# A change to a kernel

A Trainium2 kernel in raw Bass for eight cores. Each change is traced through the code before it is run; then its result is given, and at the end why.

## The inputs

From the reference program:

~~~python
kernel_name = 'mk_macaron_d2_jaxref_r8_b60e42'
~~~

The reference program's inputs, by name, type and shape, before any split over the cores:

~~~text
L0_attn_x: float32 [16, 256, 128]
L0_attn_w_qkv: float32 [6, 128, 384]
L0_attn_w_out: float32 [6, 128, 128]
L0_attn_b_out: float32 [6, 128]
L0_attn_gamma: float32 [6, 128]
L0_attn_beta: float32 [6, 128]
L0_ffn_gate_w: float32 [8, 128]
L0_ffn_w_gate: float32 [8, 64, 128]
L0_ffn_w_up: float32 [8, 64, 128]
L0_ffn_w_down: float32 [8, 128, 64]
L1_attn_W_in: float32 [128, 512]
L1_attn_conv_k: float32 [4, 1, 256]
L1_attn_conv_b: float32 [256]
L1_attn_W_xproj: float32 [256, 48]
L1_attn_W_dt: float32 [16, 256]
L1_attn_b_dt: float32 [256]
L1_attn_A_log: float32 [256, 16]
L1_attn_D: float32 [256]
L1_attn_W_out: float32 [256, 128]
L1_ffn_wqkv: float32 [2, 128, 1536]
L1_ffn_q_scale: float32 [2, 64]
L1_ffn_k_scale: float32 [2, 64]
L1_ffn_wo: float32 [2, 512, 128]
L1_ffn_ln_g: float32 [2, 128]
L1_ffn_ln_b: float32 [2, 128]
L1_ffn_w1: float32 [2, 128, 682]
L1_ffn_b1: float32 [2, 682]
L1_ffn_w2: float32 [2, 341, 128]
L1_ffn_b2: float32 [2, 128]
~~~

## The kernel

This version passes the check below. Parts that the changes do not touch are left out, as marked.

~~~python
from contextlib import ExitStack
import numpy as np
import concourse.bass as bass
from concourse import mybir
FP32 = mybir.dt.float32
BF16 = mybir.dt.bfloat16
ALU = mybir.AluOpType
ACT = mybir.ActivationFunctionType
AX = mybir.AxisListType
P = 128
CORES = 8
BATCH, SEQ_LEN, DIM = 16, 256, 128
SEQS = BATCH // CORES
# ... lines 14 to 16 left out
WARM = {
    "moe_start": 10, "moe_gate": 4, "moe_scaled": 5, "lin_start": 15, "lin_layer": 9,
    "loc_begin": {8: 4, 12: 13, 13: 2, 16: 15, 17: 1}, "loc_normed1": 5, "tail_normed": 8, "tail_up": 3,
    "tail_out": 1, "ssm_out": 11, "ssm_end": 2, "ssm_first": {0: 5, 9: 4, 10: 1, 12: 13},
# ... lines 21 to 32 left out
    def sem(self, name):
        kind = name.split("_")[0]
        if kind not in self.sems:
            self.sems[kind], self.sem_stacks[kind] = {}, self.stack.enter_context(ExitStack())
        if name not in self.sems[kind]:
            self.sems[kind][name] = self.sem_stacks[kind].enter_context(self.nc.semaphore(name))
        return self.sems[kind][name]
# ... lines 40 to 61 left out
def place_packs(k, groups, mem=None):
    for g in groups:
        k.packs[g] = k.sbuf(f"pack_{g}", list(k.dram[f"pack_{g}"].shape), FP32, mem)
        at = 0
        for n in PACKS[g]:
            shape = k.shapes[n]
            size = int(np.prod(shape[1:]))
# ... lines 69 to 72 left out
            k.const[n] = view
            at += size
def place(k):
    nc = k.nc
    k.psum = k.stack.enter_context(nc.psum_tensor("psum", [P, 8, 512], FP32))
# ... lines 78 to 81 left out
    k.ssm_pick = k.sbuf("ssm_pick", [P, 2 * SSM_STATE, P], BF16)
# ... lines 83 to 87 left out
    k.const = {}
    k.packs = {}
    place_packs(k, ("first", "loc", "ssm"))
    k.ident, k.loc_wa, k.loc_wf = k.const["ident"], k.const["loc_wa"], k.const["loc_wf"]
# ... lines 92 to 108 left out
def prepare_tables(k, pool, piece, pieces):
    nc, T, layers = k.nc, SEQ_LEN // P, k.shapes["loc_wa"][1]
    if piece == 0:
        pool.wait_ge(k.pack_loaded["loc"], 16)
    if piece < layers:
        for tab, const, by in ((k.rot_cos, "loc_cos", "loc_scale"), (k.rot_sin, "loc_sin", "loc_scale_swapped")):
            nc.gpsimd.tensor_tensor(tab[:, T * piece:T * (piece + 1)], k.const[const],
                                    k.const[by][:, piece:piece + 1].broadcast_to([P, T, 2, HEAD_DIM]), ALU.mult)
    if piece == 1:
# ... lines 118 to 123 stand in the diff
        nc.gpsimd.tensor_copy(k.ssm_pick[:, rows, :], k.const["ssm_pick"][:, rows].unsqueeze(2).broadcast_to([P, size, P]))
def keep_warm(k, pe, out, times):
    for _ in range(times):
        k.nc.tensor.matmul(out[:, 0:P], k.ident[:], k.ident[:], start=True, stop=True)
def settle(eng, sem, value):
    eng.wait_ge(sem, value)
    eng.nop(nofuse=True)
class NormBuffers:
    def __init__(self, k, name, kind, tiles, mem):
# ... lines 133 to 143 left out
        last = k.nc.vector.bn_stats(b.stats[:, j, :], tile(j))
    last.then_inc(b.stats_done, 1)
def norm_mean(k, dve, b, t):
    settle(dve, b.stats_done, t + 1)
    for j in range(b.tiles):
        last = k.nc.vector.bn_aggr(b.mv[:, j, :], b.stats[:, j, :])
    last.then_inc(b.mean_done, 1)
    dve.wait_ge(b.mean_done, t + 1)
    k.nc.vector.tensor_scalar(b.var_eps[:], b.mv[:, :, 1], EPS, None, ALU.add).then_inc(b.var_ready, 1)
# ... lines 153 to 155 left out
def norm_apply(k, dve, b, t, out, tile, done):
    dve.wait_ge(b.rstd_ready, t + 1)
    for j in range(b.tiles):
        last = k.nc.vector.tensor_scalar(out(j), tile(j), b.mv[:, j, 0:1], b.rstd[:, j:j + 1],
                                         ALU.subtract, ALU.mult)
    last.then_inc(*done)
def moe_stage(k, name, opening=False, follow=None):
    nc, psum, x = k.nc, k.psum, k.x
    wg, wu, wd = k.const["moe_wg"], k.const["moe_wu"], k.const["moe_wd"]
    gate_w, sel, rank = k.const["moe_gate"], k.moe_sel, k.const["moe_rank"]
    GT = 2
    GROUPS = TILES // GT
    W = GT * P
    C = MOE_CHUNKS
    with ExitStack() as mem:
        def sb(n, shape, dtype=FP32):
            return k.sbuf(f"{name}_{n}", shape, dtype, mem)
# ... lines 173 to 177 left out
        hT = sb("hT", [P, 2, W])
# ... lines 179 to 195 left out
        hT_ready = k.sem("moe_hT_ready")
# ... lines 197 to 210 left out
        def bank(u): return psum[:, 3 + u, 0:W]
        def onehot_bank(u): return psum[0:EXPERTS, 3 + u, W:2 * W]
        def gate_ps(s): return psum[:, 5 + s, 0:W]
        def up_ps(s): return psum[:, 5 + s, W:2 * W]
        MASK = psum[:, 7, 0:W]
        def tiles(ap, t):
            return ap[:, bass.ts(t, GT), :]
        def transpose_h(pe, t, u):
            pe.wait_ge(h_ready, t + 1)
            for j in range(GT):
                last = nc.tensor.transpose(bank(u)[:, j * P:(j + 1) * P], h[:, u, j, :], k.ident[:])
            last.then_inc(hT_in_psum, 1)
        def gate(pe, t, u):
            pe.wait_ge(hT_ready, t + 1)
            for j in range(GT):
                last = nc.tensor.matmul(bank(u)[:, j * EXPERTS:(j + 1) * EXPERTS],
                                        hT[:, u, j * P:(j + 1) * P], gate_w[:], start=True, stop=True)
            last.then_inc(logits_ready, 1)
        def transpose_scaled(pe, t, u):
            pe.wait_ge(hs_ready, t + 1)
            for j in range(GT):
                nc.tensor.transpose(bank(u)[:, j * P:(j + 1) * P], hs[:, u, j, :], k.ident[:])
# ... lines 233 to 246 left out
        def down(pe, t, u, c):
            pe.wait_ge(hid_ready, C * t + c + 1)
            for j in range(GT):
                last = nc.tensor.matmul(bank(u)[:, j * P:(j + 1) * P], hid[:, c % 2, j * P:(j + 1) * P],
# ... lines 251 to 254 left out
        def row_statistics(dve, t, u):
# ... lines 256 to 263 left out
            nc.vector.tensor_scalar(var_eps[:, u, :], mv[:, u, :, 1], EPS, None, ALU.add).then_inc(var_ready, 1)
        def normalize(dve, t, u):
            dve.wait_ge(rstd_ready, t + 1)
            for j in range(GT):
                last = nc.vector.tensor_scalar(h[:, u, j, :], x[:, bass.ts(GT * t + j, 1), :], mv[:, u, j, 0:1],
                                               rstd[:, u, j:j + 1], ALU.subtract, ALU.mult)
            last.then_inc(h_ready, 1)
        def choose(dve, t, u):
            dve.wait_ge(logits_ready, t + 1)
            logits = bank(u)[:, 0:GT * EXPERTS].rearrange("p (j e) -> p j e", e=EXPERTS)
            nc.vector.tensor_reduce(top[:, u, :], logits, AX.X, ALU.max).then_inc(top_ready, 1)
            dve.wait_ge(top_ready, t + 1)
            nc.vector.tensor_tensor(is_top[:, u], logits,
                                    top[:, u, :].unsqueeze(2).broadcast_to([P, GT, EXPERTS]),
                                    ALU.is_equal).then_inc(front[u], 1)
            dve.wait_ge(front[u], 3)
            nc.vector.tensor_tensor(ranked[:, u], is_top[:, u], rank[:], ALU.mult).then_inc(front[u], 1)
# ... lines 281 to 283 left out
            nc.vector.tensor_tensor(onehot[:, u], ranked[:, u],
                                    first[:, u, :].unsqueeze(2).broadcast_to([P, GT, EXPERTS]), ALU.is_equal)
            dve.wait_ge(tanh_ready, t + 1)
            nc.vector.tensor_scalar(rw[:, u, :], tanh[:, u, :], 0.5, 0.5, ALU.mult, ALU.add).then_inc(front[u], 1)
            dve.wait_ge(front[u], 6)
            for j in range(GT):
                last = nc.vector.tensor_scalar(hs[:, u, j, :], h[:, u, j, :], rw[:, u, j:j + 1], None, ALU.mult)
            last.then_inc(hs_ready, 1)
        def hidden(dve, t, u, c):
            s = c % 2
            dve.wait_ge(silu_ready, C * t + c + 1)
            nc.vector.tensor_tensor(su[:, s, :], silu[:, s, :], up_ps(s), ALU.mult).then_inc(su_ready, 1)
            dve.wait_ge(su_ready, C * t + c + 1)
            dve.wait_ge(mask_in_psum, C * t + c + 1)
            nc.vector.tensor_tensor(hid[:, s, :], su[:, s, :], MASK, ALU.mult).then_inc(hid_ready, 1)
        def add_result(dve, t, u):
            dve.wait_ge(out_ready, t + 1)
            nc.vector.scalar_tensor_tensor(tiles(x, t), bank(u).rearrange("p (j f) -> p j f", f=DIM), 0.5,
                                           tiles(x, t), ALU.mult, ALU.add).then_inc(x_done, 1)
        def copy_hT(act, t, u):
            act.wait_ge(hT_in_psum, t + 1)
            nc.scalar.activation(hT[:, u, :], bank(u), ACT.Copy).then_inc(hT_ready, 1)
# ... lines 306 to 308 left out
        def copy_hsT(act, t, u):
            act.wait_ge(hsT_in_psum, t + 1)
            nc.scalar.activation(hsT[:, u, :], bank(u), ACT.Copy)
            nc.scalar.activation(maskT[:, u, :], onehot_bank(u), ACT.Copy).then_inc(hsT_ready, 1)
        def silu_gate(act, t, c):
            act.wait_ge(up_done, C * t + c + 1)
            nc.scalar.activation(silu[:, c % 2, :], gate_ps(c % 2), ACT.Silu).then_inc(silu_ready, 1)
# ... lines 316 to 328 left out
        with nc.Block() as block:
            @block.tensor
            def _(pe):
                if opening:
                    pe.wait_ge(k.pack_loaded["first"], 16)
                keep_warm(k, pe, MASK, WARM["moe_start"])
                for t in range(GROUPS):
                    transpose_h(pe, t, t)
                keep_warm(k, pe, MASK, WARM["moe_gate"])
                for t in range(GROUPS):
                    gate(pe, t, t)
                keep_warm(k, pe, MASK, WARM["moe_scaled"])
# ... lines 341 to 354 left out
                if follow:
                    for n in REST:
                        keep_warm(k, pe, MASK, WARM["loc_begin"].get(n, 0))
                        follow.pe(pe, n)
            @block.vector
            def _(dve):
# ... lines 361 to 364 left out
                if opening:
                    dve.wait_ge(k.pack_loaded["first"], 16)
                    nc.vector.tensor_copy(k.moe_sel[:], k.const["moe_sel"]).then_inc(k.sel_ready, 1)
# ... lines 368 to 409 left out
def linear_attention_stage(k, name="lin"):
    nc, psum, x, y = k.nc, k.psum, k.x, k.y
    T = SEQ_LEN // P
    gamma, beta, bias = k.const["lin_gamma"], k.const["lin_beta"], k.const["lin_bias"]
    LAYERS = k.shapes["lin_w"][1]
    with ExitStack() as mem:
        def sb(n, shape):
            return k.sbuf(f"{name}_{n}", shape, FP32, mem)
        h = sb("h", [P, SEQS, T, DIM])
        hT = sb("hT", [P, SEQS, SEQ_LEN])
# ... lines 420 to 430 left out
        def sem(n):
            return k.sem(f"{name}_{n}")
        y_ready, h_ready, bias_added = sem("y_ready"), sem("h_ready"), sem("bias_added")
        hT_in_psum, hT_ready = sem("hT_in_psum"), sem("hT_ready")
# ... lines 435 to 441 left out
        def W_q(l): return k.const["lin_w"][:, l, 0:DIM]
        def W_k(l): return k.const["lin_w"][:, l, DIM:2 * DIM]
        def W_v(l): return k.const["lin_w"][:, l, 2 * DIM:3 * DIM]
        def W_out(l): return k.const["lin_w"][:, l, 3 * DIM:4 * DIM]
        def part(s, bank, at, n): return psum[:, 4 * s + bank, at:at + n]
# ... lines 447 to 464 left out
        def project_q(pe, l, s):
            pe.wait_ge(hT_ready, unit(l, s) + 1)
            nc.tensor.matmul(q_ps(s), W_q(l), hT[:, s, :], start=True, stop=True).then_inc(q_in_psum, 1)
        def project_k(pe, l, s):
            for j in range(T):
                last = nc.tensor.matmul(k_ps(s)[:, tile(j)], hT[:, s, tile(j)], W_k(l), start=True, stop=True)
            last.then_inc(k_in_psum, 1)
        def project_v(pe, l, s):
            nc.tensor.matmul(v_ps(s), W_v(l), hT[:, s, :], start=True, stop=True).then_inc(v_in_psum, 1)
# ... lines 474 to 512 left out
        def scale_q(dve, l, s):
            dve.wait_ge(expq_in_psum, unit(l, s) + 1)
            dve.wait_ge(inv_k_ready, unit(l, s) + 1)
            for j in range(T):
                last = nc.vector.tensor_scalar(expq[:, s, j, :], expq_ps(s)[:, tile(j)], inv_k[:, s, j:j + 1], None, ALU.mult)
            last.then_inc(expq_ready, 1)
        def scale_M(dve, l, s):
            dve.wait_ge(MT_in_psum, unit(l, s) + 1)
            dve.wait_ge(inv_q_ready, unit(l, s) + 1)
            nc.vector.tensor_scalar(MT[:, s, :], MT_ps(s), inv_q[:, s, :], None, ALU.mult).then_inc(MT_ready, 1)
        def add_out(dve, l, s):
# ... lines 524 to 526 left out
            nc.vector.tensor_tensor(rows, out_ps(s).rearrange("p (j f) -> p j f", f=DIM), rows, ALU.add).then_inc(y_ready, 1)
        def copy_hT(act, l, s):
            act.wait_ge(hT_in_psum, unit(l, s) + 1)
            nc.scalar.activation(hT[:, s, :], hT_ps(s), ACT.Identity, bias=beta[:, l:l + 1], scale=gamma[:, l:l + 1])\
              .then_inc(hT_ready, 1)
        def exp_q(act, l, s):
            act.wait_ge(max_q_ready, unit(l, s) + 1)
            nc.scalar.activation(expq_T[:, s, :], q_ps(s), ACT.Exp, bias=neg_max_q[:, s, :], accum_out=sum_q[:, s, :])\
              .then_inc(exp_q_ready, 1)
        def exp_k(act, l, s):
            act.wait_ge(max_k_ready, unit(l, s) + 1)
            for j in range(T):
                last = nc.scalar.activation(expk[:, s, j, :], k_ps(s)[:, tile(j)], ACT.Exp, bias=neg_max_k[:, s, j:j + 1],
                                            accum_out=sum_k[:, s, j:j + 1])
            last.then_inc(exp_k_ready, 1)
        def copy_vT(act, l, s):
            act.wait_ge(v_in_psum, unit(l, s) + 1)
            nc.scalar.activation(vT[:, s, :], v_ps(s), ACT.Copy).then_inc(vT_ready, 1)
        def copy_G(act, l, s):
            act.wait_ge(G_in_psum, unit(l, s) + 1)
            nc.scalar.activation(G[:, s, :], G_ps(s), ACT.Copy).then_inc(G_ready, 1)
        def add_bias(pool, l, s):
            settle(pool, h_ready, unit(l, s) + 1)
            rows = y[:, rows_of(s), :]
            nc.gpsimd.tensor_tensor(rows, rows, bias[:, l:l + 1, :].broadcast_to([P, T, DIM]), ALU.add).then_inc(bias_added, 1)
        with nc.Block() as block:
            @block.tensor
            def _(pe):
                keep_warm(k, pe, hT_ps(0), WARM["lin_start"])
                for l in range(LAYERS):
                    keep_warm(k, pe, hT_ps(0), WARM["lin_layer"])
# ... lines 558 to 574 left out
            def _(dve):
# ... lines 576 to 605 left out
                for s in range(SEQS):
                    dve.wait_ge(y_ready, unit(LAYERS, s) + 1)
                    nc.vector.tensor_tensor(x[:, rows_of(s), :], x[:, rows_of(s), :], y[:, rows_of(s), :], ALU.add)
# ... lines 609 to 631 left out
SSM_INNER, SSM_STATE, SSM_RANK, SSM_TAPS = 256, 16, 16, 4
def state_space(k, name, mem):
    nc, psum, x = k.nc, k.psum, k.x
    GT = SEQ_LEN // P
    GROUPS = TILES // GT
    W = GT * P
    GS = W // SEQ_LEN
    C = SSM_INNER // P
    N = SSM_STATE
    PAD = SSM_TAPS - 1
    DEPTH = 4
# ... lines 643 to 657 stand in the diff
    high = sb("high", [P, W], BF16)
    rest = sb("rest", [P, W])
    dt_low = sb("dt_low", [SSM_RANK, W])
    soft = sb("soft", [P, C, W])
    soft_pos = sb("soft_pos", [P, C, W])
    dt = sb("dt", [P, 2, C, W])
    dtu = sb("dtu", [P, 2, C, W])
    norm = NormBuffers(k, f"{name}_norm", f"{name}_norm", GT, mem)
    A_exp_ready = k.sem(f"{name}_A_exp_ready")
    A_ready = k.sem(f"{name}_A_ready")
    starts_zero = k.sem(f"{name}_starts_zero")
    padding_zero = k.sem(f"{name}_padding_zero")
    h_ready = k.sem(f"{name}_h_ready")
# ... lines 671 to 679 stand in the diff
    bc_ready = k.sem(f"{name}_bc_ready")
    low_ready = k.sem(f"{name}_low_ready")
    dt_in_psum = k.sem(f"{name}_dt_in_psum")
    soft_steps = k.sem(f"{name}_soft_steps")
    soft_ready = k.sem(f"{name}_soft_ready")
    dt_ready = k.sem(f"{name}_dt_ready")
    dtu_ready = k.sem(f"{name}_dtu_ready")
    b_in_psum = k.sem(f"{name}_b_in_psum")
    c_in_psum = k.sem(f"{name}_c_in_psum")
    decay_ready = k.sem(f"{name}_decay_ready")
    c_ready = k.sem(f"{name}_c_ready")
    drive_ready = k.sem(f"{name}_drive_ready")
    state_ready = k.sem(f"{name}_state_ready")
    read_ready = k.sem(f"{name}_read_ready")
    y_added = k.sem(f"{name}_y_added")
    y_left = k.sem(f"{name}_y_left")
    gated_ready = k.sem(f"{name}_gated_ready")
# ... lines 697 to 702 stand in the diff
    WARM_BANK = psum[:, 3, :]
    LEFT_AT = 8
    def drive_of(t, n):
        return DRIVE_BANK if t + 1 < GROUPS or n < LEFT_AT else drive[:, n % 2]
    def y_bank(c): return psum[:, 7, c * W:(c + 1) * W]
    def out_bank(t): return FA if t + 1 < GROUPS else b_bank(0)
    def ahead(t, u, nxt, m):
        return (t, u, m) if m < N else (nxt, 1 - u, m - N)
    def pe_front(pe, n, t, u):
        if n == 3:
            pe.wait_ge(h_ready, t + 1)
            for j in range(GT):
                last = nc.tensor.transpose(FB[:, j * P:(j + 1) * P], h[:, j, :], k.ident[:])
            last.then_inc(hT_in_psum, 1)
# ... lines 717 to 731 stand in the diff
        if n == 10:
            pe.wait_ge(bc_ready, t + 1)
            pe.wait_ge(low_ready, t + 1)
            for c, bank in enumerate((FA, FB)):
                last = nc.tensor.matmul(bank, w_dt[:, c * P:(c + 1) * P], dt_low[:], start=True, stop=True)
            last.then_inc(dt_in_psum, 1)
    def b_rows(u, n):
        nc.tensor.matmul(b_bank(n), pick[:, n, :], bc[:, u, :], start=True, stop=True).then_inc(b_in_psum, 1)
    def c_rows(u, n):
        nc.tensor.matmul(C_BANK, pick[:, N + n, :], bc[:, u, :], start=True, stop=True).then_inc(c_in_psum, 1)
    def pe_rows_ahead(pe, t, u, nxt, n):
        g, v, m = ahead(t, u, nxt, n + 2)
# ... lines 744 to 748 left out
        g, v, m = ahead(t, u, nxt, n + 1)
# ... lines 750 to 763 left out
            for c in range(C):
                last = nc.tensor.matmul(out_bank(t)[:, j * P:(j + 1) * P], gated[:, c, j * P:(j + 1) * P],
                                        w_out[:, c, :], start=(c == 0), stop=(c == C - 1))
        last.then_inc(out_in_psum, 1)
    def pe_first(pe):
        pe.wait_ge(bc_ready, 1)
        b_rows(0, 0)
        b_rows(0, 1)
        c_rows(0, 0)
# ... lines 773 to 778 stand in the diff
                accumulate(pe, t, n - LAG, prev)
            elif prev is not None:
                accumulate(pe, prev, N + n - LAG, None)
            if n == OUT_AT and prev is not None:
                pe_out(pe, prev)
            if nxt is not None:
                pe_front(pe, n, nxt, 1 - u)
            else:
                if n == LEFT_AT:
                    pe.wait_ge(state_ready, DEPTH + N * t + LEFT_AT)
                follow.pe(pe, n)
    def dve_front(dve, n, t, u):
        def tile(j): return x[:, bass.ts(GT * t + j, 1), :]
        if n == 2:
            norm_statistics(k, dve, norm, t, tile)
# ... lines 794 to 812 stand in the diff
            dve.wait_ge(split_steps, 3 * t + 1)
            nc.vector.tensor_tensor(rest[64:P, :], FA[64:P, :], high[64:P, :], ALU.subtract).then_inc(split_steps, 1)
            dve.wait_ge(split_steps, 3 * t + 2)
            nc.vector.tensor_copy(high[96:P, :], rest[96:P, :]).then_inc(split_steps, 1)
            nc.vector.tensor_copy(bc[64:96, u, :], rest[64:96, :])
            dve.wait_ge(split_steps, 3 * t + 3)
            nc.vector.tensor_tensor(bc[96:P, u, :], rest[96:P, :], high[96:P, :], ALU.subtract).then_inc(bc_ready, 1)
        if n == 13:
            dve.wait_ge(soft_ready, t + 1)
            nc.vector.tensor_tensor(dt[:, u], soft[:], soft_pos[:], ALU.add).then_inc(dt_ready, 1)
            dve.wait_ge(dt_ready, t + 1)
            nc.vector.tensor_tensor(dtu[:, u], dt[:, u], u_act[:, u], ALU.mult).then_inc(dtu_ready, 1)
    def dve_gate(dve, t, u):
        dve.wait_ge(y_added, DEPTH + N * (t + 1))
        for c in range(C):
            last = nc.vector.scalar_tensor_tensor(gated[:, c, :], u_act[:, u, c, :], skip[:, c:c + 1],
                                                  y_bank(c), ALU.mult, ALU.add)
        last.then_inc(y_left, 1)
    def pool_gate(pool, t, u):
        settle(pool, y_left, t + 1)
        nc.gpsimd.tensor_tensor(gated[:], gated[:], z_act[:, u], ALU.mult).then_inc(gated_ready, 1)
    def dve_out(dve, t):
        dve.wait_ge(out_in_psum, t + 1)
        group = x[:, bass.ts(t, GT), :]
        nc.vector.tensor_tensor(group, out_bank(t).rearrange("p (j f) -> p j f", f=DIM), group, ALU.add).then_inc(x_done, 1)
    def dve_drive(dve, t, u, n):
# ... lines 839 to 843 left out
        nc.vector.tensor_tensor(drive_of(t, n), dtu[:, u],
                                psum[:, 4 + n % 2:5 + n % 2, 0:W].broadcast_to([P, C, W]), ALU.mult).then_inc(drive_ready, 1)
    def dve_scan(dve, t, n):
# ... lines 847 to 850 left out
        nc.vector.tensor_tensor_scan(state[:, n % DEPTH].rearrange("p c w -> p (c w)"),
                                     decay[:, n % DEPTH].rearrange("p s l -> p (s l)"),
                                     drive_of(t, n).rearrange("p c w -> p (c w)"), 0.0, ALU.mult, ALU.add)\
          .then_inc(state_ready, 1)
    def dve_work(dve, t, u, nxt, prev, follow):
        for n in range(N):
            dve_scan(dve, t, n)
            g, v, m = ahead(t, u, nxt, n + 1)
# ... lines 859 to 863 left out
                if n == OUT_AT + 1:
                    dve_out(dve, prev)
            if nxt is not None:
                dve_front(dve, n, nxt, 1 - u)
            else:
                if n == OUT_AT + 2:
                    settle(dve, x_done, 1)
                follow.dve(dve, n)
# ... lines 872 to 891 stand in the diff
            nc.scalar.activation(bc[0:64, u, :], FA[0:64, :], ACT.Copy).then_inc(low_ready, 1)
        if n == 12:
            act.wait_ge(dt_in_psum, t + 1)
            for c, bank in enumerate((FA, FB)):
                nc.scalar.activation(soft_pos[:, c, :], bank, ACT.Relu, bias=b_dt[:, c:c + 1])
                last = nc.scalar.activation(soft[:, c, :], bank, ACT.Abs, bias=b_dt[:, c:c + 1])
            last.then_inc(soft_steps, 1)
            act.wait_ge(soft_steps, 2 * t + 1)
            nc.scalar.activation(soft[:], soft[:], ACT.Exp, scale=-1.0).then_inc(soft_steps, 1)
            act.wait_ge(soft_steps, 2 * t + 2)
            nc.scalar.activation(soft[:], soft[:], ACT.Ln, bias=1.0).then_inc(soft_ready, 1)
    def act_decay(act, t, u, n):
# ... lines 904 to 906 left out
        for c in range(C):
            last = nc.scalar.activation(decay[:, n % DEPTH, GS * c:GS * (c + 1), 1:SEQ_LEN],
# ... lines 909 to 911 left out
    def act_work(act, t, u, nxt, prev, follow):
        for n in range(N):
            act.wait_ge(c_in_psum, N * t + n + 1)
            act.wait_ge(read_ready, N * t + n + 1)
            nc.scalar.activation(c_row[:, n % DEPTH, :], C_BANK, ACT.Copy).then_inc(c_ready, 1)
            g, v, m = ahead(t, u, nxt, n + 1)
            if g is not None:
                act_decay(act, g, v, m)
            if nxt is not None:
                act_front(act, n, nxt, 1 - u)
# ... lines 922 to 926 left out
    def pool_work(pool, t, u, nxt, prev, follow):
        for n in range(N):
# ... lines 929 to 932 left out
            nc.gpsimd.tensor_tensor(read[:, s], state[:, s],
                                    c_row[:, s:s + 1, :].broadcast_to([P, C, W]), ALU.mult).then_inc(read_ready, 1)
            if n == GATE_AT and prev is not None:
                pool_gate(pool, prev, 1 - u)
            if nxt is not None:
                pool_front(pool, n, nxt, 1 - u)
            else:
                follow.pool(pool, n)
# ... lines 941 to 947 stand in the diff
        for t in range(GROUPS):
            yield t, t % 2, t + 1 if t + 1 < GROUPS else None, t - 1 if t > 0 else None
    def main(follow):
        nonlocal decay, drive, state, c_row, read, gated
        with ExitStack() as work:
            def sb(n, shape):
                return k.sbuf(f"{name}_{n}", shape, FP32, work)
            decay = sb("decay", [P, DEPTH, C * GS, SEQ_LEN])
# ... lines 956 to 960 left out
            with nc.Block() as block:
                @block.tensor
                def _(pe):
# ... lines 964 to 970 left out
                    keep_warm(k, pe, C_BANK, WARM["ssm_out"])
                    pe_out(pe, GROUPS - 1)
                    keep_warm(k, pe, C_BANK, WARM["ssm_end"])
# ... lines 974 to 1012 left out
def local_attention(k, name, mem):
    nc, psum, x, y = k.nc, k.psum, k.x, k.y
    T = SEQ_LEN // P
# ... lines 1016 to 1020 left out
    C = HID_CHUNKS
    mask, ident_bf = k.loc_mask, k.loc_ident
    shift, carry = k.const["loc_shift"], k.const["loc_carry"]
    ln_g, ln_b, b1, b2 = (k.const[f"loc_{n}"] for n in ("lng", "lnb", "b1", "b2"))
# ... lines 1025 to 1029 left out
    def sb(n, shape, dtype=FP32):
        return k.sbuf(f"{name}_{n}", shape, dtype, mem)
    hT = sb("hT", [P, SEQS, SEQ_LEN])
# ... lines 1033 to 1042 left out
    def sem(n):
        return k.sem(f"loc_{n}")
    edge_zero, x_done = sem("edge_zero"), sem("x_done")
    y_for_attn, y_for_ffn = sem("y_for_attn"), sem("y_for_ffn")
    hT_in_psum, hT_ready = sem("hT_in_psum"), sem("hT_ready")
# ... lines 1048 to 1063 left out
    HT = psum[:, 3, 0:SEQ_LEN]
    def qk_bank(j, b): return psum[:, 2 * j + b, :]
    def v_bank(j): return psum[:, j, :]
    def qkT_bank(j, b): return psum[:, (2 + b, b)[j], :]
    def score_bank(a): return psum[:, 4 + a, :]
    def o_bank(half): return psum[:, 4 + 2 * half, :]
    ATTN = psum[:, 5, 0:SEQ_LEN]
    def f_half(s, bank, half): return psum[:, 4 * s + bank, half * SEQ_LEN:(half + 1) * SEQ_LEN]
# ... lines 1072 to 1086 left out
    def project(pe, l, s, j, b):
        pe.wait_ge(hT_ready, 2 * (unit(l, s) + 1))
        nc.tensor.matmul(qk_bank(j, b), hT[:, s, j * P:(j + 1) * P], w_qkv(l)[:, b * INNER:(b + 1) * INNER],
                         start=True, stop=True).then_inc(qk_in_psum[b], 1)
    def project_v(pe, l, s, j):
        pe.wait_ge((by_sin_ready[0], square_ready[1])[j], T * unit(l, s) + 1)
        nc.tensor.matmul(v_bank(j), hT[:, s, j * P:(j + 1) * P], w_qkv(l)[:, QK:QK + INNER], start=True, stop=True)\
# ... lines 1094 to 1105 left out
    def scores(pe, l, s, half):
# ... lines 1107 to 1119 left out
        W = WINDOW
# ... lines 1121 to 1187 left out
    def table(tab, l, j, b, cols):
        return tab[:, T * l + j, b:b + 1, cols].broadcast_to([P, HEADS, cols.stop - cols.start])
    def rotate(dve, l, s, j, b):
# ... lines 1191 to 1196 left out
        nc.vector.tensor_tensor(by_head(qk[:, j, b * INNER:(b + 1) * INNER]), raw,
                                table(rot_cos, l, j, b, slice(0, HEAD_DIM)), ALU.mult)
        nc.vector.tensor_tensor(out[:, :, lo], raw[:, :, hi], table(rot_sin, l, j, b, lo), ALU.mult)
        nc.vector.tensor_tensor(out[:, :, hi], raw[:, :, lo], table(rot_sin, l, j, b, hi), ALU.mult)\
# ... lines 1201 to 1203 left out
    def head_squares(dve, l, s, j, b):
        i = T * unit(l, s) + j
        dve.wait_ge(square_ready[b], i + 1)
        nc.vector.tensor_reduce(ss[:, s, j, of(b)], by_head(square[:, j, b * INNER:(b + 1) * INNER]), AX.X, ALU.add)\
          .then_inc(ss_ready[b], 1)
    def unit_norm(dve, l, s, j, b):
# ... lines 1210 to 1213 left out
        nc.vector.scalar_tensor_tensor(half, inv_norm[:, s, j, of(b)].unsqueeze(2).broadcast_to([P, HEADS, HEAD_DIM]),
                                       INV_NORM_MAX, half, ALU.min, ALU.mult).then_inc(rot_ready[b], 1)
# ... lines 1216 to 1221 left out
    def divide(dve, l, s, a):
# ... lines 1223 to 1226 left out
        nc.vector.tensor_tensor(by_row(prob[:, a]), by_row(prob[:, a]),
                                inv_total[:, a, :].unsqueeze(2).broadcast_to([P, STEPS, P]),
                                ALU.mult).then_inc(prob_ready, 1)
    def add_attention(dve, l, s):
        dve.wait_ge(attn_in_psum, unit(l, s) + 1)
        rows = y[:, rows_of(s), :]
        nc.vector.tensor_tensor(rows, ATTN.rearrange("p (j f) -> p j f", f=DIM), rows, ALU.add).then_inc(y_for_ffn, 1)
    def ffn_statistics(dve, l, s):
# ... lines 1235 to 1245 left out
        nc.vector.tensor_scalar(f_var[:, s, :], f_mv[:, s, :, 1], EPS, None, ALU.add).then_inc(f_var_ready, 1)
    def ffn_normalize(dve, l, s):
        dve.wait_ge(f_rstd_ready, unit(l, s) + 1)
        for j in range(T):
            for h, src in ((0, y[:, T * s + j, 0:DIM // 2]), (1, shifted_ps(s)[:, j, :])):
                last = nc.vector.tensor_scalar(fh[:, s, j, h * DIM // 2:(h + 1) * DIM // 2], src, f_mv[:, s, j, 0:1],
                                               f_rstd[:, s, j:j + 1], ALU.subtract, ALU.mult)
        last.then_inc(fh_ready, 1)
    def ffn_affine(dve, l, s):
        dve.wait_ge(fhT_in_psum, unit(l, s) + 1)
        nc.vector.tensor_scalar(fhT[:, s, :], f_half(s, 1, 0), ln_g[:, l:l + 1], ln_b[:, l:l + 1],
                                ALU.mult, ALU.add).then_inc(fhT_ready, 1)
    def hidden(dve, l, s, c):
        dve.wait_ge(gelu_ready, C * unit(l, s) + c + 1)
        nc.vector.scalar_tensor_tensor(hid[:, s, c, :], a_ps(s, c), b1[:, 2 * C * l + c:2 * C * l + c + 1],
                                       gelu[:, s, c, :], ALU.add, ALU.mult).then_inc(hid_ready, 1)
    def add_ffn(dve, l, s):
# ... lines 1263 to 1265 left out
        nc.vector.tensor_tensor(rows, f_half(s, 0, 1).rearrange("p (j f) -> p j f", f=DIM), rows,
                                ALU.add).then_inc(y_for_attn, 1)
    def shifted_copy(dst, src, done):
        H = DIM // 2
        nc.scalar.activation(dst[0:H, :], src[0:H, :], ACT.Copy).then_inc(done, 1)
        nc.scalar.activation(dst[H:DIM, 1:SEQ_LEN], src[H:DIM, 0:SEQ_LEN - 1], ACT.Copy).then_inc(done, 1)
    def copy_hT(act, l, s):
        act.wait_ge(hT_in_psum, unit(l, s) + 1)
        shifted_copy(hT[:, s, :], HT, hT_ready)
# ... lines 1275 to 1278 left out
    def copy_v(act, l, s, j):
        act.wait_ge(v_in_psum, T * unit(l, s) + j + 1)
        half = slice(WINDOW, P) if j == 0 else slice(0, WINDOW)
        nc.scalar.activation(v_mid[half, s, :], v_bank(j)[half, :], ACT.Copy)
        nc.scalar.activation(v[:, s, j, :], v_bank(j), ACT.Copy).then_inc(v_ready, 1)
    def copy_qkT(act, l, s, j, b):
        act.wait_ge(qkT_in_psum[b], T * unit(l, s) + j + 1)
        nc.scalar.activation((qT, kT)[b][:, s, :, j * P:(j + 1) * P],
                             qkT_bank(j, b).rearrange("p (c n) -> p c n", n=P), ACT.Copy).then_inc(qkT_ready[b], 1)
    def exponential(act, l, s, a):
        act.wait_ge(top_ready, STEPS * unit(l, s) + a + 1)
        for g in range(STEPS):
            cols = slice(g * P, (g + 1) * P)
            last = nc.scalar.activation(prob[:, a, cols], score_bank(a)[:, cols], ACT.Exp,
                                        bias=neg_top[:, a, g:g + 1], accum_out=total[:, a, g:g + 1])
        last.then_inc(exp_ready, 1)
    def copy_prob_T(act, l, s, a):
        act.wait_ge(prob_T_in_psum, STEPS * unit(l, s) + a + 1)
        nc.scalar.activation(prob_T[:, a, :], score_bank(a), ACT.Copy).then_inc(prob_T_ready, 1)
    def copy_oT(act, l, s, half):
        act.wait_ge(oT_in_psum, 2 * unit(l, s) + half + 1)
        after(act, attn_in_psum, unit(l, s))
        nc.scalar.activation(oT[:, HALF * half:HALF * (half + 1), :],
                             o_bank(half).rearrange("p (c n) -> p c n", n=SEQ_LEN), ACT.Copy).then_inc(oT_ready, 1)
    def gate(act, l, s, c):
        act.wait_ge(up_done, C * unit(l, s) + c + 1)
        i = 2 * C * l + C + c
        nc.scalar.activation(gelu[:, s, c, :], g_ps(s, c), ACT.Gelu, bias=b1[:, i:i + 1]).then_inc(gelu_ready, 1)
    def add_sin(pool, l, s, j, b):
# ... lines 1308 to 1310 left out
        nc.gpsimd.tensor_tensor(qk[:, j, half], qk[:, j, half], by_sin[:, j, half], ALU.add)\
# ... lines 1312 to 1319 left out
    def add_bias(pool, l, s):
        settle(pool, fh_ready, unit(l, s) + 1)
        rows = y[:, rows_of(s), :]
        nc.gpsimd.tensor_tensor(rows, rows, b2[:, l:l + 1, :].broadcast_to([P, T, DIM]), ALU.add).then_inc(bias_added, 1)
# ... lines 1324 to 1329 left out
    def finish(dve, s):
        dve.wait_ge(y_for_attn, SEQS * LAYERS + s + 1)
        nc.vector.scalar_tensor_tensor(x[:, rows_of(s), :], y[:, rows_of(s), :], 0.5, x[:, rows_of(s), :],
                                       ALU.mult, ALU.add).then_inc(x_done, 1)
# ... lines 1334 to 1345 left out
    def begin_dve(dve, n):
        if n == 6:
            nc.vector.memset(hT[DIM // 2:DIM, :, 0:1], 0.0).then_inc(edge_zero, 1)
# ... lines 1349 to 1390 left out
    def run(follow):
        nonlocal neg_top, total, inv_total, prob, prob_T, oT, f_stats, f_mv, f_var, f_rstd, fh, fhT, gelu, hid
        with ExitStack() as work:
            def sb(n, shape):
                return k.sbuf(f"{name}{1 if follow else 2}_{n}", shape, FP32, work)
# ... lines 1396 to 1409 left out
            with nc.Block() as block:
                @block.tensor
                def _(pe):
                    for l in range(LAYERS):
# ... lines 1414 to 1451 left out
                        if more:
                            transpose_rows(pe, l + 1, 0)
                        weighted(pe, l, 1, 1)
                        if more:
                            project(pe, l + 1, 0, 0, KEYS)
                        if not more and follow:
                            follow.pe(pe, 4)
                        attention_out(pe, l, 1)
# ... lines 1460 to 1466 stand in the diff
                        if more:
# ... lines 1468 to 1474 stand in the diff
                            keep_warm(k, pe, psum[:, 7, :], WARM["loc_normed1"])
                        if not more and follow:
                            follow.pe(pe, 9)
# ... lines 1478 to 1484 stand in the diff
                            transpose_qk(pe, l + 1, 0, 0, KEYS)
                            transpose_qk(pe, l + 1, 0, 1, KEYS)
                        up(pe, l, 1, 2)
                        if not more and follow:
                            follow.pe(pe, 10)
                        down(pe, l, 1, 0)
                        down(pe, l, 1, 1)
                        if more:
# ... lines 1493 to 1496 left out
                def _(dve):
# ... lines 1498 to 1501 left out
                    for l in range(LAYERS):
# ... lines 1503 to 1534 left out
                        divide(dve, l, 1, 3)
                        hidden(dve, l, 0, 0)
                        hidden(dve, l, 0, 1)
                        hidden(dve, l, 0, 2)
                        add_ffn(dve, l, 0)
                        if more:
                            rotate(dve, l + 1, 0, 0, KEYS)
                        if not more:
                            finish(dve, 0)
# ... lines 1544 to 1553 stand in the diff
                        ffn_statistics(dve, l, 1)
                        if more:
                            head_squares(dve, l + 1, 0, 0, QUERIES)
                        ffn_normalize(dve, l, 1)
                        if more:
                            head_squares(dve, l + 1, 0, 1, QUERIES)
                            rotate(dve, l + 1, 0, 1, KEYS)
                            unit_norm(dve, l + 1, 0, 0, KEYS)
                            rotate(dve, l + 1, 0, 0, QUERIES)
# ... lines 1563 to 1582 left out
                def _(act):
                    if follow:
                        follow.prepare_act(act)
                    for l in range(LAYERS):
# ... lines 1587 to 1622 left out
                        if not more and follow:
                            follow.act(act, 4)
                        copy_oT(act, l, 1, 1)
                        if more:
                            square_qk(act, l + 1, 0, 0, KEYS)
                            square_qk(act, l + 1, 0, 0, QUERIES)
                            square_qk(act, l + 1, 0, 1, QUERIES)
                        if not more and follow:
                            follow.act(act, 5)
# ... lines 1632 to 1639 stand in the diff
                            copy_qkT(act, l + 1, 0, 0, KEYS)
                        gate(act, l, 1, 1)
                        if not more and follow:
                            follow.act(act, 10)
                        gate(act, l, 1, 2)
                        if more:
                            copy_qkT(act, l + 1, 0, 1, KEYS)
                        if not more and follow:
                            follow.act(act, 12)
# ... lines 1649 to 1690 left out
def build(nc, dram, shapes):
    with ExitStack() as stack:
# ... lines 1693 to 1702 left out
        ssm = state_space(k, "ssm", stack)
        local.run(follow=ssm)
        k.clear("loc")
        ssm.run(follow=local)
        local.run(follow=None)
        store_stage(k)
def shape_constants():
    c = {"ident": np.eye(P, dtype=np.float32)}
    expert_of = 2 * np.arange(MOE_CHUNKS)[:, None] + np.arange(P)[None, :] // EXPERT_HID
    c["moe_sel"] = (np.arange(EXPERTS)[:, None, None] == expert_of[None]).astype(np.float32)
    c["moe_rank"] = np.broadcast_to(EXPERTS - np.arange(EXPERTS, dtype=np.float32), (P, 2, EXPERTS))
    pick = np.tile(np.eye(2 * SSM_STATE, dtype=np.float32), (P // (2 * SSM_STATE), 1))
    pick[0:2 * SSM_STATE] = 0
    c["ssm_pick"] = pick
    f = np.float32
    half = np.arange(0, HEAD_DIM, 2, dtype=f)
    inv_freq = f(1.0) / f(10000.0) ** (half / f(HEAD_DIM))
    pos = np.arange(SEQ_LEN, dtype=f)
# ... lines 1721 to 1723 left out
    both = np.stack([8 * stretch, 1 / stretch], axis=1)
    cos, sin = np.cos(angle)[:, None] * both, np.sin(angle)[:, None] * both
    def by_tile(v):
        return v.reshape(SEQ_LEN // P, P, 2, HEAD_DIM).swapaxes(0, 1).astype(f)
    c["loc_cos"] = by_tile(np.concatenate([cos, cos], axis=-1))
    c["loc_sin"] = by_tile(np.concatenate([-sin, sin], axis=-1))
    i, j = np.arange(WINDOW)[:, None], np.arange(WINDOW)[None, :]
    own, before, never = j <= i, j >= i, np.zeros((WINDOW, WINDOW), bool)
    rows = [np.concatenate([own, never], 1), np.concatenate([before, own], 1),
            np.concatenate([own, before], 1), np.concatenate([before, own], 1)]
    pairs = np.concatenate([np.concatenate(rows[0:2]), np.concatenate(rows[2:4])], axis=1)
    c["loc_mask"] = np.where(np.tile(pairs, (1, 2)), 0, MASKED).astype(np.float32)
    c["loc_shift"] = np.eye(P, k=1, dtype=np.float32)
    c["loc_carry"] = np.eye(P, k=-(P - 1), dtype=np.float32)
    return c
def layouts(i):
# ... lines 1740 to 1745 left out
    a["lin_w"] = np.concatenate([qkv, i["L0_attn_w_out"]], axis=2).swapaxes(0, 1)
    a["lin_gamma"] = i["L0_attn_gamma"].T
    a["lin_beta"] = i["L0_attn_beta"].T
    a["lin_bias"] = np.broadcast_to(i["L0_attn_b_out"], (P,) + i["L0_attn_b_out"].shape)
    chunks = SSM_INNER // P
    def by_chunk(v):
        return v.reshape((chunks, P) + v.shape[1:]).swapaxes(0, 1)
    a["ssm_win"] = i["L1_attn_W_in"]
    wx = i["L1_attn_W_xproj"]
    low, rows = wx[:, :SSM_RANK], wx[:, SSM_RANK:]
# ... lines 1756 to 1762 stand in the diff
    a["ssm_alog"] = by_chunk(i["L1_attn_A_log"])
    layers = i["L1_ffn_wo"].shape[0]
    w_o = i["L1_ffn_wo"].reshape(layers, INNER // P, P, DIM).transpose(0, 2, 1, 3).reshape(layers, P, -1)
    a["loc_wa"] = np.concatenate([i["L1_ffn_wqkv"], w_o], axis=2).swapaxes(0, 1)
    hid = i["L1_ffn_w2"].shape[1]
    def pad(v, axis):
        width = [(0, 0)] * v.ndim
        width[axis] = (0, HID_CHUNKS * P - hid)
        return np.pad(v, width)
    w1, b1 = i["L1_ffn_w1"], i["L1_ffn_b1"]
    w2 = pad(i["L1_ffn_w2"], 1).reshape(layers, HID_CHUNKS, P, DIM).transpose(0, 2, 1, 3).reshape(layers, P, -1)
    a["loc_wf"] = np.concatenate([pad(w1[..., :hid], 2), pad(w1[..., hid:], 2), w2], axis=2).swapaxes(0, 1)
    b1 = np.stack([pad(b1[:, :hid], 1), pad(b1[:, hid:], 1)], axis=1)
    a["loc_b1"] = b1.reshape(layers * 2 * HID_CHUNKS, P).T
    a["loc_b2"] = np.broadcast_to(i["L1_ffn_b2"], (P,) + i["L1_ffn_b2"].shape)
    a["loc_lng"] = i["L1_ffn_ln_g"].T
    a["loc_lnb"] = i["L1_ffn_ln_b"].T
    scale = np.stack([i["L1_ffn_q_scale"], i["L1_ffn_k_scale"]], axis=1)
    a["loc_scale"] = np.broadcast_to(scale, (P,) + scale.shape)
    a["loc_scale_swapped"] = np.broadcast_to(np.roll(scale, HEAD_DIM // 2, axis=-1), (P,) + scale.shape)
    return a
PACKS = {
    "first": ("ident", "moe_gate", "moe_rank", "moe_sel"),
    "moe": ("moe_wg", "moe_wu", "moe_wd"),
# ... lines 1787 to 1793 stand in the diff
    rows = [a.reshape(a.shape[0], -1) for a in (arrays[n] for n in names)]
    return np.concatenate([np.pad(r, ((0, P - r.shape[0]), (0, 0))) for r in rows], axis=1)
def by_core(x):
    return x.reshape(CORES, TILES, P, DIM).transpose(0, 2, 1, 3)
def program(nc, arrays, shapes):
    dram = {n: nc.dram_tensor(n, a.shape, mybir.dt.from_np(a.dtype), kind="ExternalInput").ap()
            for n, a in arrays.items()}
    dram["out"] = nc.dram_tensor("out", (P, TILES, DIM), FP32, kind="ExternalOutput").ap()
    build(nc, dram, shapes)
def kernel(**inputs):
    import concourse.bacc as _bacc
    from concourse.bass_utils import run_bass_kernel_spmd as _run
    inputs = {n: np.asarray(v) for n, v in inputs.items()}
    arrays = layouts(inputs) | shape_constants()
    shared = {f"pack_{g}": np.ascontiguousarray(pack(arrays, names)) for g, names in PACKS.items()}
    shapes = {n: a.shape for n, a in arrays.items()}
    x = by_core(inputs["L0_attn_x"])
    per_core = [{"x": np.ascontiguousarray(x[c])} | shared for c in range(CORES)]
# ... lines 1812 to 1814 left out
    out = np.stack([r["out"] for r in results])
    return out.transpose(0, 2, 1, 3).reshape(BATCH, SEQ_LEN, DIM)
~~~

## The check

Each version is built for the chip and then run in the instruction-level simulator with its race detector on. The run must end, and the outputs must be finite and agree with the reference within bounds. A version can fail by a data race, a semaphore race, a deadlock, NaN or inf, wrong values, a read of memory that it has not written, or a refusal by the build. The simulator fills memory that was never written with NaN and refuses most reads of bytes that still belong to an earlier tile.

## Change 1, to the kernel above

~~~diff
--- before.py
+++ after.py
@@ -118,6 +118,9 @@
         nc.gpsimd.tensor_copy(k.loc_mask[:], k.const["loc_mask"])
         nc.gpsimd.tensor_copy(k.loc_ident[:], k.ident)
         pool.wait_ge(k.pack_loaded["ssm"], 16)
+        nc.gpsimd.tensor_tensor(k.const["ssm_wtap"][:], k.const["ssm_wtap"][:],
+                                k.const["ssm_win"][:, 0:SSM_INNER].unsqueeze(1).broadcast_to([P, SSM_TAPS, SSM_INNER]),
+                                ALU.mult)
     if piece >= layers:
         size = 2 * SSM_STATE // (pieces - layers)
         rows = slice((piece - layers) * size, (piece - layers + 1) * size)
@@ -643,15 +646,13 @@
     GATE_AT, OUT_AT = 3, 4
     LAG = 2
     w_in, w_x, w_dt, w_out = k.const["ssm_win"], k.const["ssm_wx"], k.const["ssm_wdt"], k.const["ssm_wout"]
-    taps, conv_b, b_dt, skip = k.const["ssm_taps"], k.const["ssm_convb"], k.const["ssm_bdt"], k.const["ssm_d"]
+    w_tap, conv_b, b_dt, skip = k.const["ssm_wtap"], k.const["ssm_convb"], k.const["ssm_bdt"], k.const["ssm_d"]
     a_log, pick = k.const["ssm_alog"], k.ssm_pick
     def sb(n, shape, dtype=FP32):
         return k.sbuf(f"{name}_{n}", shape, dtype, mem)
     A = sb("A", [P, C, N])
     h = sb("h", [P, GT, P])
-    hT = sb("hT", [P, W])
-    padded = sb("padded", [P, C, GS, PAD + SEQ_LEN])
-    conv = sb("conv", [P, C, GS, SEQ_LEN])
+    hT = sb("hT", [P, PAD + W])
     u_act = sb("u_act", [P, 2, C, W])
     z_act = sb("z_act", [P, 2, C, W])
     bc = sb("bc", [P, 2, W], BF16)
@@ -671,9 +672,8 @@
     hT_in_psum = k.sem(f"{name}_hT_in_psum")
     hT_ready = k.sem(f"{name}_hT_ready")
     xin_in_psum = k.sem(f"{name}_xin_in_psum")
-    xin_ready = k.sem(f"{name}_xin_ready")
     z_in_psum = k.sem(f"{name}_z_in_psum")
-    conv_steps = k.sem(f"{name}_conv_steps")
+    z_ready = k.sem(f"{name}_z_ready")
     u_ready = k.sem(f"{name}_u_ready")
     xdbl_in_psum = k.sem(f"{name}_xdbl_in_psum")
     split_steps = k.sem(f"{name}_split_steps")
@@ -697,6 +697,7 @@
     out_in_psum = k.sem(f"{name}_out_in_psum")
     x_done = k.sem(f"{name}_x_done")
     FA, FB = psum[:, 0, 0:W], psum[:, 1, 0:W]
+    Z_BANK = psum[:, 3, :].rearrange("p (c w) -> p c w", c=C)
     def b_bank(n): return psum[:, 4 + n % 2, 0:W]
     C_BANK = psum[:, 6, 0:W]
     DRIVE_BANK = psum[:, 2, 0:C * W].rearrange("p (c w) -> p c w", c=C)
@@ -717,15 +718,16 @@
         if n == 4:
             pe.wait_ge(hT_ready, t + 1)
             for c, bank in enumerate((FA, FB)):
-                last = nc.tensor.matmul(bank, w_in[:, c * P:(c + 1) * P], hT[:], start=True, stop=True)
-            last.then_inc(xin_in_psum, 1)
+                for tap in range(SSM_TAPS):
+                    nc.tensor.matmul(bank, w_tap[:, tap, c * P:(c + 1) * P], hT[:, tap:tap + W],
+                                     start=(tap == 0), stop=(tap == SSM_TAPS - 1)).then_inc(xin_in_psum, 1)
         if n == 6:
-            pe.wait_ge(xin_ready, t + 1)
-            for c, bank in enumerate((FA, FB)):
-                last = nc.tensor.matmul(bank, w_in[:, (C + c) * P:(C + c + 1) * P], hT[:], start=True, stop=True)
+            for c in range(C):
+                last = nc.tensor.matmul(Z_BANK[:, c, :], w_in[:, (C + c) * P:(C + c + 1) * P], hT[:, PAD:PAD + W],
+                                        start=True, stop=True)
             last.then_inc(z_in_psum, 1)
         if n == 9:
-            pe.wait_ge(u_ready, t + 1)
+            pe.wait_ge(u_ready, C * (t + 1))
             for c in range(C):
                 last = nc.tensor.matmul(FA, w_x[:, c, :], u_act[:, u, c, :], start=(c == 0), stop=(c == C - 1))
             last.then_inc(xdbl_in_psum, 1)
@@ -773,6 +775,8 @@
     def pe_work(pe, t, u, nxt, prev, follow):
         for n in range(N):
             if nxt is not None:
+                if n == 9:
+                    pe.wait_ge(z_ready, nxt + 1)
                 keep_warm(k, pe, WARM_BANK, WARM["ssm_first"].get(n, 0))
             pe_rows_ahead(pe, t, u, nxt, n)
             if n >= LAG:
@@ -794,19 +798,6 @@
             norm_mean(k, dve, norm, t)
         if n == 3:
             norm_apply(k, dve, norm, t, lambda j: h[:, j:j + 1, :], tile, (h_ready, 1))
-        if 5 <= n < 5 + SSM_TAPS:
-            tap = n - 5
-            if tap == 0:
-                dve.wait_ge(xin_ready, t + 1)
-            for c in range(C):
-                src = padded[:, c, :, tap:tap + SEQ_LEN]
-                if tap == 0:
-                    nc.vector.tensor_scalar(conv[:, c], src, taps[:, c, 0:1], conv_b[:, c:c + 1],
-                                            ALU.mult, ALU.add).then_inc(conv_steps, 1)
-                else:
-                    dve.wait_ge(conv_steps, C * SSM_TAPS * t + C * (tap - 1) + c + 1)
-                    nc.vector.scalar_tensor_tensor(conv[:, c], src, taps[:, c, tap:tap + 1], conv[:, c],
-                                                   ALU.mult, ALU.add).then_inc(conv_steps, 1)
         if n == 10:
             dve.wait_ge(xdbl_in_psum, t + 1)
             nc.vector.tensor_copy(high[64:P, :], FA[64:P, :]).then_inc(split_steps, 1)
@@ -872,20 +863,14 @@
     def act_front(act, n, t, u):
         if n == 4:
             act.wait_ge(hT_in_psum, t + 1)
-            nc.scalar.activation(hT[:], FB, ACT.Copy).then_inc(hT_ready, 1)
+            act.wait_ge(padding_zero, 1)
+            nc.scalar.activation(hT[:, PAD:PAD + W], FB, ACT.Copy).then_inc(hT_ready, 1)
         if n == 5:
-            act.wait_ge(padding_zero, 1)
-            act.wait_ge(xin_in_psum, t + 1)
             for c, bank in enumerate((FA, FB)):
-                last = nc.scalar.activation(padded[:, c, :, PAD:PAD + SEQ_LEN],
-                                            bank.rearrange("p (q l) -> p q l", l=SEQ_LEN), ACT.Copy)
-            last.then_inc(xin_ready, 1)
-        if n == 9:
+                act.wait_ge(xin_in_psum, C * SSM_TAPS * t + SSM_TAPS * (c + 1))
+                nc.scalar.activation(u_act[:, u, c, :], bank, ACT.Silu, bias=conv_b[:, c:c + 1]).then_inc(u_ready, 1)
             act.wait_ge(z_in_psum, t + 1)
-            for c, bank in enumerate((FA, FB)):
-                nc.scalar.activation(z_act[:, u, c, :], bank, ACT.Silu)
-            act.wait_ge(conv_steps, C * SSM_TAPS * (t + 1))
-            nc.scalar.activation(u_act[:, u], conv[:].rearrange("p c q l -> p c (q l)"), ACT.Silu).then_inc(u_ready, 1)
+            nc.scalar.activation(z_act[:, u], Z_BANK, ACT.Silu).then_inc(z_ready, 1)
         if n == 10:
             act.wait_ge(xdbl_in_psum, t + 1)
             nc.scalar.activation(dt_low[:], FA[0:SSM_RANK, :], ACT.Copy)
@@ -941,7 +926,7 @@
     def prepare_act(act):
         nc.scalar.activation(A[:], a_log, ACT.Exp).then_inc(A_exp_ready, 1)
     def prepare_dve(dve):
-        nc.vector.memset(padded[:], 0.0).then_inc(padding_zero, 1)
+        nc.vector.memset(hT[:, 0:PAD], 0.0).then_inc(padding_zero, 1)
         dve.wait_ge(A_exp_ready, 1)
         nc.vector.tensor_scalar(A[:], A[:], -1.0, None, ALU.mult).then_inc(A_ready, 1)
     def groups():
@@ -1460,7 +1445,7 @@
                         if more:
                             project(pe, l + 1, 0, 0, QUERIES)
                         if not more:
-                            keep_warm(k, pe, psum[:, 3, :], WARM["tail_out"])
+                            keep_warm(k, pe, psum[:, 2, :], WARM["tail_out"])
                         shift_rows(pe, l, 1)
                         if not more and follow:
                             follow.pe(pe, 6)
@@ -1468,7 +1453,7 @@
                             project(pe, l + 1, 0, 1, QUERIES)
                             project(pe, l + 1, 0, 1, KEYS)
                         if not more:
-                            keep_warm(k, pe, psum[:, 3, :], WARM["tail_normed"])
+                            keep_warm(k, pe, psum[:, 2, :], WARM["tail_normed"])
                         transpose_normed(pe, l, 1)
                         if more:
                             project_v(pe, l + 1, 0, 1)
@@ -1478,7 +1463,7 @@
                         if more:
                             project_v(pe, l + 1, 0, 0)
                         if not more:
-                            keep_warm(k, pe, psum[:, 3, :], WARM["tail_up"])
+                            keep_warm(k, pe, psum[:, 2, :], WARM["tail_up"])
                         up(pe, l, 1, 0)
                         up(pe, l, 1, 1)
                         if more:
@@ -1544,10 +1529,6 @@
                         if not more and follow:
                             follow.dve(dve, 2)
                             follow.dve(dve, 3)
-                            follow.dve(dve, 5)
-                            follow.dve(dve, 6)
-                            follow.dve(dve, 7)
-                            follow.dve(dve, 8)
                         add_attention(dve, l, 1)
                         if more:
                             head_squares(dve, l + 1, 0, 0, KEYS)
@@ -1632,8 +1613,6 @@
                         if more:
                             square_qk(act, l + 1, 0, 1, KEYS)
                             copy_v(act, l + 1, 0, 1)
-                        if not more and follow:
-                            follow.act(act, 9)
                         gate(act, l, 1, 0)
                         if more:
                             copy_v(act, l + 1, 0, 0)
@@ -1756,7 +1735,7 @@
     a["ssm_wx"] = by_chunk(np.concatenate([low, np.zeros_like(low), rows, rows, rows], axis=1))
     a["ssm_wdt"] = i["L1_attn_W_dt"]
     a["ssm_wout"] = by_chunk(i["L1_attn_W_out"])
-    a["ssm_taps"] = by_chunk(i["L1_attn_conv_k"][:, 0, :].T)
+    a["ssm_wtap"] = np.broadcast_to(i["L1_attn_conv_k"][:, 0, :], (P, SSM_TAPS, SSM_INNER))
     a["ssm_convb"] = by_chunk(i["L1_attn_conv_b"])
     a["ssm_bdt"] = by_chunk(i["L1_attn_b_dt"])
     a["ssm_d"] = by_chunk(i["L1_attn_D"])
@@ -1787,7 +1766,7 @@
     "lin": ("lin_w", "lin_gamma", "lin_beta", "lin_bias"),
     "loc": ("loc_cos", "loc_sin", "loc_scale", "loc_scale_swapped", "loc_mask", "loc_shift", "loc_carry",
             "loc_b1", "loc_b2", "loc_lng", "loc_lnb", "loc_wa", "loc_wf"),
-    "ssm": ("ssm_pick", "ssm_win", "ssm_wx", "ssm_wdt", "ssm_wout", "ssm_taps", "ssm_convb", "ssm_bdt", "ssm_d",
+    "ssm": ("ssm_pick", "ssm_win", "ssm_wx", "ssm_wdt", "ssm_wout", "ssm_wtap", "ssm_convb", "ssm_bdt", "ssm_d",
             "ssm_alog"),
 }
 def pack(arrays, names):
~~~

### Trace

**Step 1. Hunks in order.**
- prepare_tables: Pool multiplies `ssm_wtap` in place by `ssm_win[:, 0:256]`.
- Setup: `w_tap` replaces `taps`. `padded` and `conv` go. `hT` becomes [P, 3 + 256].
- Semaphores: `xin_ready` and `conv_steps` go, `z_ready` is added, `u_ready` counts per chunk.
- `Z_BANK` is all of PSUM bank 3.
- pe_front 4: four accumulating matmuls per chunk, 8 increments. pe_front 6: z into bank 3, without the `xin_ready` wait. pe_front 9: `u_ready` wait is `C*(t+1)`.
- pe_work: wait on `z_ready` at n == 9.
- DVE taps are removed. act_front 5 now does both u and z; act_front 9 is gone.
- The memset covers `hT[:, 0:PAD]`.
- Local tail warm-ups move from bank 3 to bank 2. The follow calls for DVE 5 to 8 and ACT 9 are dropped.
- Layout and pack: `ssm_taps` becomes `ssm_wtap`.

**Step 2. Sizes and algebra.** TILES is 2*256/128 = 4 (the slice `bass.ts(t, GT)` over x agrees), GT = 2, so GROUPS = 2, W = 256, GS = 1, C = 2. `conv_k[:, 0, :]` must be [4, 256], since its transpose went through `by_chunk`. Broadcasting it to (128, 4, 256) is right. Output column l is the sum over tap of wtap·hT[l + tap], with columns 0 to 2 zero. That equals the old padded convolution, up to rounding. The bias now enters in the Silu activation, so the values agree.

**Step 3. Who writes w_tap before PE reads it?** The Pool product follows `pool.wait_ge(k.pack_loaded["ssm"], 16)`, so both operands are loaded. It has no increment, like the neighbouring `ssm_pick` copy. Both are consumed in later Blocks, and the Block's closing join is not printed, so no fault can be shown here. The operands are fp32 in SBUF, legal on Pool. The ssm pack grows by 4096 - 32 = 4064 bytes per partition. The state-space buffers shrink by 2072 + 2048 - 12 = 4108. The peak in the MoE stage cannot be formed from the printed lines.

**Step 4. PSUM state.** FA and FB are banks 0 and 1, and each accumulation group has its own bank. ACT waits for 8t+4 before FA and 8t+8 before FB. The Trainium skill's TensorE page states that matmuls complete in program order, so count 4 means chunk 0 is complete. The two z matmuls share bank 3 with disjoint columns and `start=True`. Clearing bits there harms nothing, because neither accumulates further. Does a warm-up hit Z_BANK while ACT reads it? For group 1, z is written at n = 6 and the next warm-up into bank 3 is at n = 9, behind `pe.wait_ge(z_ready, nxt + 1)`. That closes it.

**Step 5. Tail warm-ups in bank 2.** With ssm following, `follow.pe(pe, 4)` precedes them and waits for `hT_ready`. That traces back to `h_ready`, which DVE gives after `hidden(dve, l, 0, 2)` and `add_ffn(dve, l, 0)`. Sequence 0's readers of bank 2 are then finished. For the last run, the PE lines that place `down` for sequence 0 are left out, so nothing can be shown against it.

**Step 6. Group 0, inside the local Block.** ACT runs front 4, copy_oT(1,1), then front 5, which waits for xin 4 and 8 and then z 1. PE gives xin at follow 4. It gives z at follow 6, after attention_out and shift_rows. attention_out needs copy_oT(1,1), which ACT issued before front 5. What shift_rows waits for is not printed; the natural producer, add_attention on DVE, needs `attn_in_psum` and the DVE follows 2 and 3, none of them behind ACT front 5. No cycle appears. Front 4 now waits for `padding_zero`, given by the memset in `prepare_dve`. That memset comes before its wait on `A_exp_ready`.

**Step 7. Group 1, inside the ssm Block, t = 0, nxt = 1.** Here ACT and PE run in step over n. ACT at n does three things in order:
- waits `c_in_psum >= n + 1` and copies C_BANK to c_row with `.then_inc(c_ready, 1)`;
- runs `act_decay` for n+1;
- runs `act_front(act, n, 1, 1)`.

PE at n runs `pe_rows_ahead` (b row n+2, c row n+1), then accumulate n-2, then `pe_front(pe, n, 1, 1)`.

C_BANK is the single bank 6: `C_BANK = psum[:, 6, 0:W]`. Writing c row n+1 there must come after ACT has copied row n. The wait line lies in the omitted part of `pe_rows_ahead`. The count it needs is fixed by the data: `c_ready >= n + 1`, since otherwise row n is overwritten and banks collide in the passing code.

**Step 8. Running it.**
- n = 0: PE writes c row 1 after ACT copies row 0.
- n = 4: ACT copies row 4, then front 4 waits for `hT_in_psum` 2, given by PE front 3. PE at 4 writes c row 5, and front 4 issues the eight tap matmuls.
- n = 5: ACT copies row 5 (`c_ready` = 6), decays row 6, and in front 5 waits for xin 12 and 16. Both arrive from PE front 4, and both u activations run. Then `act.wait_ge(z_in_psum, 2)`. PE at 5 needs `c_ready >= 6`, which is met; it writes c row 6 and has no front work.
- n = 6: PE enters `pe_rows_ahead` to write c row 7 and needs `c_ready >= 7`. That increment is ACT's copy at the top of n = 6. ACT is still in n = 5, waiting for z 2. The z matmuls are in PE's `if n == 6`, after `pe_rows_ahead`.

ACT waits for PE's front 6, and PE waits for ACT's copy 6.

**Step 9. Could another order save it?** PE's queue can pull weight loads ahead, but not matmuls, and ACT is strictly FIFO. No other line increments `z_in_psum`. The old waits fit the limit: ACT 4, 5, 9, 10 and 12 waited for PE 3, 4, 6, 9 and 10, always an earlier n. The new wait at ACT 5 for PE 6 is the only one reaching forward. The PE wait for `z_ready` at n = 9 is never reached.

**Step 10. Other places.** `u_ready` at 2(t+1) matches two increments per group. DVE's read of `u_act` at n = 13 follows `soft_ready`, given by later ACT work. Neither adds a fault.

**Step 11. Weighing.** The cycle at n = 5/6 does not depend on the schedule. It rests on one unseen wait, which the single C bank forces. Values and banks look sound. The forecast is a deadlock in the ssm Block during group 0's loop; the remaining doubt is the omitted wait's exact place.

Verdict before the run: it deadlocks (chance of passing: 7 in 100).

### Result

The version deadlocked.

~~~text
DeadlockException: Deadlock detected!
simulate(): machine quiescent with 43 timeline(s) still parked — deadlock:
  core 0 I-3277: parked on SemWait { wait: SyncWait { sync_type: semaphore, id: 250, ant_name: Some("ssm_c_ready"), wait_mode: sem_ge_imm, wait_value: Some(7), wait_reg: None }, receive_overhead_ns: 29 }
  core 0 I-3618: parked on SemWait { wait: SyncWait { sync_type: semaphore, id: 249, ant_name: Some("ssm_decay_ready"), wait_mode: sem_ge_imm, wait_value: Some(8), wait_reg: None }, receive_overhead_ns: 11 }
  core 0 I-3914: parked on SemWait { wait: SyncWait { sync_type: semaphore, id: 235, ant_name: Some("ssm_z_in_psum"), wait_mode: sem_ge_imm, wait_value: Some(2), wait_reg: None }, receive_overhead_ns: 8 }
[cut]
~~~

## Trying a fix

Step 8 found it: `ssm_z_in_psum` at 2 is ACT's wait in front 5, and `ssm_c_ready` at 7 is PE's before front 6. The `ssm_decay_ready` wait at 8 is downstream. The z matmuls must be issued by PE front 4; they need only `hT_ready`.

~~~diff
--- before.py
+++ after.py
@@ -722,5 +722,4 @@
                     nc.tensor.matmul(bank, w_tap[:, tap, c * P:(c + 1) * P], hT[:, tap:tap + W],
                                      start=(tap == 0), stop=(tap == SSM_TAPS - 1)).then_inc(xin_in_psum, 1)
-        if n == 6:
             for c in range(C):
                 last = nc.tensor.matmul(Z_BANK[:, c, :], w_in[:, (C + c) * P:(C + c + 1) * P], hT[:, PAD:PAD + W],
~~~

PE front 4 gives both `xin_in_psum` and `z_in_psum`, so ACT front 5 waits only on an earlier n. All counts stay. Bank 3 is taken earlier: in the ssm Block its next warm-up is behind `z_ready`, and in the local tail only `attention_out`, a bank 2 warm-up and `shift_rows` lie between the calls. An unprinted bank 3 access, or a fault hidden later in the run, remains the risk. Chance of passing: 88 in 100.

The patched version passed the check.

The pass confirms that z issued in PE front 4 breaks the cycle and that bank 3 is free there, `attention_out` and `shift_rows` in between included; the patched version was not run on a chip. The patch cures the fault with no wait added and gives up nothing of the change. Besides `hT_ready`, the z matmuls need bank 3 free, so "they need only" is too narrow. "Must be issued by PE front 4" is too strict: by step 8, PE at n = 5 needs, of ACT's copies, only `c_ready` at 6, which ACT has given, so z issued there would also break this cycle, but the local tail has no `follow.pe(pe, 5)` between its calls for 4 and 6 and would need one. `follow.pe(pe, 6)` stays, though `pe_front` has no branch for 6.

## Why change 1 failed

Two in-order instruction streams must not each wait for an increment that stands behind the other's wait; the rule comes from the code. Before the change ACT waited for z at n = 9, after PE's n = 6, and that distance protected these lines.

A chip would hang too: the Trainium skill's TensorE page keeps matmuls in program order and calls ScalarE strict FIFO, so neither wait can be met.

The trace in hindsight. The forecast was right, by the real cause. Step 8 decided it: at n = 5 ACT has made six copies, rows 0 to 5, against the seven that PE needs at n = 6. Steps 7 and 8 inferred the left-out wait in `pe_rows_ahead` from the single C bank; the message settles it with `wait_value: Some(7)`. Step 6's `shift_rows` wait and step 5's last local run rested on left-out lines; the patched version keeps both the new ACT order and the bank 2 warm-ups, and it passed.

To carry over. When a wait moves to an earlier step of a software-pipelined loop, or its producer to a later one, tabulate for each engine pair the step of the wait and the step of its producer. If the producer's step is the same or later, check what that engine must first receive from the waiting one.
